# A change to a kernel

A Trainium2 kernel in raw Bass. Each change is traced through the code before it is run; then its result is given, and at the end why.

## The inputs

From the reference program:

~~~python
kernel_name = 'mk_audio_tower_d2_tok_audfeat512_r4_7933b7'
~~~

The reference program's inputs, by name, type and shape:

~~~text
x: float32 [8, 64, 256]
L0_tok_weight: float32 [128, 64, 9]
L0_tok_bias: float32 [128]
L0_attn_w_qkv: float32 [384, 128]
L0_attn_w_proj: float32 [128, 128]
L0_attn_b_proj: float32 [128]
L0_attn_paramR: float32 [1]
L0_ffn_Wg: float32 [128, 16]
L0_ffn_bg: float32 [16]
L0_ffn_We: float32 [16, 128, 128]
L0_ffn_be: float32 [16, 128]
L1_attn_Wq: float32 [512, 128]
L1_attn_Wk: float32 [512, 128]
L1_attn_Wv: float32 [512, 128]
L1_attn_Wo: float32 [128, 512]
L1_ffn_gate_w: float32 [128, 8]
L1_ffn_gate_b: float32 [8]
L1_ffn_w1: float32 [8, 128, 256]
L1_ffn_b1: float32 [8, 256]
L1_ffn_w2: float32 [8, 256, 128]
L1_ffn_b2: float32 [8, 128]
~~~

## The kernel

This version passes the check below. Parts that the changes do not touch are left out, as marked.

~~~python
from contextlib import ExitStack
import numpy as np
import concourse.bass as bass
from concourse import mybir
ALU = mybir.AluOpType
ACT = mybir.ActivationFunctionType
AX = mybir.AxisListType
F32 = mybir.dt.float32
BF16 = mybir.dt.bfloat16
U32 = mybir.dt.uint32
P = 128
B, CIN, L = 8, 64, 256
C, TAPS, PAD = 128, 9, 4
NT = B * L // P
H, DH = 8, 16
NHEAD = B * H
NPIECE = 3
KROWS = NPIECE * DH
QROW = 64
ROWS = QROW + NPIECE
LANES = 4
CHUNK = LANES * L
HALF = CHUNK // 2
EARLY, ATTEND = 7, 6
NCHUNK = DH // LANES
NUNIT = 2 * NHEAD
GUARD = 1e-7
LANE_SCALE = 2.0 ** 31
EXP_EVEN = 0x7F000000
EXP_FLIP = 0x7F800000
ATTN_EPS = 1e-6
LN_EPS = 1e-5
MAGIC = 1.5 * 2.0 ** 23
PI = float(np.float32(np.pi))
HALF_PI = float(np.nextafter(np.float32(np.pi / 2), np.float32(0)))
E0 = 16
H1, D1 = 8, 64
INNER = H1 * D1
E1, F1 = 8, 256
NG = 4
def build(nc, x, conv_w, conv_b, w_qk, w_v, w_proj, b_proj, param_r, gate0_w, gate0_b, exp0_w, exp0_b,
          wq1, wk1, wv1, wo1, gate1_w, gate1_b, w1, b1, w2, b2, neg_mask, ident_in, out):
    with ExitStack() as ctx:
        def sb(name, shape, dt=F32):
            return ctx.enter_context(nc.sbuf_tensor(name, shape, dt))
        def sem(name):
            return ctx.enter_context(nc.semaphore(name))
        pair = [ctx.enter_context(nc.psum_tensor(f"pair{i}", [P, 1024], F32)) for i in range(4)]
        bank = [pair[i // 2][:, (i % 2) * 512:(i % 2 + 1) * 512] for i in range(8)]
        q_dram = nc.dram_tensor("q_pieces", [NPIECE, 2, NHEAD, DH * L], BF16, kind="Internal").ap()
        k_dram = nc.dram_tensor("k_pieces", [NPIECE, NHEAD, DH, 2, L], BF16, kind="Internal").ap()
        ident = sb("ident", [P, P])
        ones = sb("ones", [P, P])
# ... lines 54 to 84 left out
        qk = sb("qk", [P, 2, 2, B * L])
        rest = sb("rest", [P, 2, B * L])
        piece = [[sb(f"piece{p}_{s}", [P, 2, B * L], BF16) for s in range(2)] for p in range(2)]
# ... lines 88 to 140 left out
        LNC = [0]
        def ln_math(dve, nth):
            def step(ins):
                LNC[0] += 1
                ins.then_inc(ln_chain, 1)
                dve.wait_ge(ln_chain, LNC[0])
            dve.wait_ge(stats_done, NT * (nth + 1))
# ... lines 148 to 154 left out
            step(nc.vector.tensor_scalar(v2, v, 1.0 / C, LN_EPS, ALU.mult, ALU.add))
            nc.vector.scalar_tensor_tensor(var, d2, 0.25, v2, ALU.mult, ALU.add).then_inc(ln_var, 1)
            dve.wait_ge(ln_std, nth + 1)
            step(nc.vector.reciprocal(y, sd))
# ... lines 159 to 162 left out
        def ln_sqrt(act, nth):
            act.wait_ge(ln_var, nth + 1)
            nc.scalar.activation(ln[:, 8, :], ln[:, 7, :], ACT.Sqrt).then_inc(ln_std, 1)
        class Turn:
            def __init__(self, name):
                self.norm_ready = sem(name + "_norm_ready")
                self.norm_used = sem(name + "_norm_used")
                self.turned = sem(name + "_turned")
                self.copied = sem(name + "_copied")
                self.t_used = sem(name + "_t_used")
        t2, t5, t6, t7, t8 = (Turn(f"t{n}") for n in (2, 5, 6, 7, 8))
        qkv_done = sem("qkv_done"); qk_taken = sem("qk_taken"); v_taken = sem("v_taken")
        red = sem("red"); hi_done = sem("hi_done"); sub_done = sem("sub_done"); piece_out = [sem(f"piece_out{n}") for n in range(2 * NPIECE)]
        op_in = [sem(f"op_in{i}") for i in range(2)]; op_zero = sem("op_zero"); op_one = sem("op_one"); op_mask = sem("op_mask")
        mm_num = sem("mm_num"); mm_den = sem("mm_den"); sin_done = sem("sin_done")
        num_used = sem("num_used"); den_used = sem("den_used")
        mm_early = sem("mm_early"); early_taken = sem("early_taken"); num_first = sem("num_first"); guard_set = sem("guard_set")
        den8_done = sem("den8_done"); num8_done = sem("num8_done"); scale_done = sem("scale_done")
        den_scaled = sem("den_scaled"); num_scaled = sem("num_scaled"); den_f_done = sem("den_f_done"); den_pair_done = sem("den_pair_done"); num_x_done = sem("num_x_done")
        num_f_done = sem("num_f_done"); rec_done = sem("rec_done")
        ratio_ready = sem("ratio_ready"); sq_done = sem("sq_done"); w4_ready = sem("w4_ready")
        av_done = sem("av_done"); av_copied = sem("av_copied")
        o_chain = sem("o_chain"); proj_done = sem("proj_done"); proj_taken = sem("proj_taken"); h_sum = sem("h_sum")
        g_sum = sem("g_sum"); g_mm = sem("g_mm"); g_chain = sem("g_chain"); g_act = sem("g_act")
        g_idx = sem("g_idx"); g_row = sem("g_row"); g_in = [sem(f"g_in{i}") for i in range(4)]
        g_copied = sem("g_copied"); y_done = sem("y_done"); y_taken = sem("y_taken"); y_sum = sem("y_sum")
        p_done = sem("p_done"); p_act = sem("p_act"); p_dve = sem("p_dve")
        s_done = sem("s_done"); s_max = sem("s_max"); s_exp = sem("s_exp")
        pt_done = sem("pt_done"); pt_copied = sem("pt_copied"); pv_done = sem("pv_done"); o_norm = sem("o_norm")
        rr = sem("rr"); ot_done = sem("ot_done"); ot_copied = sem("ot_copied"); wo_done = sem("wo_done"); wo_sum = sem("wo_sum")
        h_add = sem("h_add")
        l_done = sem("l_done"); l_taken = sem("l_taken"); r_iota = sem("r_iota"); r_chain = sem("r_chain"); r_exp = sem("r_exp")
        wp_ready = sem("wp_ready"); wp_turned = sem("wp_turned"); wp_copied = sem("wp_copied")
        b2_done = sem("b2_done"); h_done = sem("h_done"); hid_ready = sem("hid_ready")
        e_done = sem("e_done"); e_sum = sem("e_sum"); out_done = sem("out_done"); wp_zero = sem("wp_zero")
        def wait(eng, s, value):
            if not isinstance(value, int) or value > 0:
                eng.wait_ge(s, value)
        nW = [0, 0, 0]
        block = ctx.enter_context(nc.Block())
        @block.sync
        def _(sp):
            def load(dst, src, s, k):
                sp.dma_start(dst, src).then_inc(s, 16)
                nW[k] += 16
            cw = conv_w[0:8].rearrange("(j two) c o -> two c j o", two=2)
            load(conv_w_sb[0:CIN, 0:4, :], cw[0], s_w, 0)
            load(conv_w_sb[CIN:P, 0:4, :], cw[1], s_w, 0)
            load(conv_w_sb[0:CIN, 4, :], conv_w[8], s_w, 0)
            load(conv_b_sb[:, :], conv_b.rearrange("(a n) -> a n", a=1).to_broadcast([P, C]), s_w, 0)
            sp.wait_ge(x_clear, 2)
            with sp.Fori(0, B // 2) as it:
                for j in range(2):
                    sp.wait_ge(x_free, it * 2 + j + 1)
                    src = x[bass.ds(it * 2 + j, 1)].rearrange("a c l -> (a c) l")
                    sp.dma_start(xs[j][0:CIN, PAD:PAD + L], src).then_inc(x_in[j], 16)
                    sp.dma_start(xs[j][CIN:P, PAD - 1:PAD - 1 + L], src).then_inc(x_in[j], 16)
            sp.wait_ge(op_zero, 4)
            for j in range(2):
                for s in range(2):
                    sp.dma_start(q_op[j][0:KROWS, s, :], neg_mask).then_inc(op_mask, 16)
            for n in range(2 * NPIECE):
                p, s = n // 2, n % 2
                sp.wait_ge(hi_done, n + 1)
                t = piece[p % 2][s]
                sp.dma_start(q_dram[p, s].rearrange("(b g) (d t) -> (g d) b t", g=H, d=DH),
                             t[:, 0, :].rearrange("p (b t) -> p b t", b=B)).then_inc(piece_out[n], 16)
                sp.dma_start(k_dram[p, :, :, s, :].rearrange("(b g) d t -> (g d) b t", g=H),
                             t[:, 1, :].rearrange("p (b t) -> p b t", b=B)).then_inc(piece_out[n], 16)
            for n in range(2 * NPIECE):
                sp.wait_ge(piece_out[n], 32)
            def load_operands(i, j):
                if not isinstance(i, int):
                    sp.wait_ge(mm_den, i * 6 - 6)
                sp.dma_start(k_op[j][0:KROWS, :, :].rearrange("r s t -> r (s t)"),
                             k_dram[:, bass.ds(i, 1)].rearrange("p i d s t -> p (i d) (s t)")).then_inc(op_in[j], 16)
                sp.dma_start(q_op[j][QROW:QROW + NPIECE, :, :],
                             q_dram[:, :, bass.ds(i, 1), :].rearrange("p s i n -> p s (i n)")).then_inc(op_in[j], 16)
            for j in range(2):
                load_operands(j, j)
            with sp.Fori(1, NHEAD // 2) as it:
                for j in range(2):
                    load_operands(it * 2 + j, j)
            sp.wait_ge(g_idx, 1)
            sp.dma_start(idx_row[0:1, :], idx0[:, 0:1]).then_inc(g_row, 16)
            sp.wait_ge(g_row, 16)
            for i in range(B):
                j = i % 4
                wait(sp, y_sum, 2 * (i - 3))
                e = sp.value_load(idx_row[0:1, i:i + 1], min_val=0, max_val=E0 - 1)
                sp.dma_start(w_sel[j][:, :], exp0_w[bass.ds(e, 1)].rearrange("a d o -> (a d) o")).then_inc(g_in[j], 16)
                sp.dma_start(b_sel[j][:, :], exp0_b[bass.ds(e, 1), :].to_broadcast([P, C])).then_inc(g_in[j], 16)
            sp.wait_ge(e_sum, 1)
            sp.dma_start(out.rearrange("b (u p) c -> p (b u) c", p=P), h[:, :, :]).then_inc(out_done, 16)
            sp.wait_ge(out_done, 16)
        @block.gpsimd
        def _(pool):
            for j in range(2):
                nc.gpsimd.memset(xs[j][:, :], 0.0).then_inc(x_clear, 1)
            nc.gpsimd.memset(v_ext[:, :, :, :], 1.0).then_inc(v_set, 1)
            nc.gpsimd.memset(ones[:, :], 1.0).then_inc(s_ones, 1)
            for j in range(2):
                nc.gpsimd.memset(k_op[j][:, :, :], 0.0).then_inc(op_zero, 1)
                nc.gpsimd.memset(q_op[j][:, :, :], 0.0).then_inc(op_zero, 1)
            pool.wait_ge(op_zero, 4)
            for j in range(2):
                nc.gpsimd.memset(k_op[j][QROW:QROW + NPIECE, :, :], 1.0).then_inc(op_one, 1)
            pool.wait_ge(op_one, 2)
            nc.gpsimd.memset(w_pad[:, :, :], 0.0).then_inc(wp_zero, 1)
            nc.gpsimd.memset(guard_col[:, :], GUARD * LANE_SCALE).then_inc(guard_set, 1)
            nc.gpsimd.iota(iota[:, :, :], pattern=[[0, NT], [1, E1]], base=0, channel_multiplier=0,
                           allow_small_or_imprecise_dtypes=True).then_inc(r_iota, 1)
            def half(dst, src, n):
                return nc.gpsimd.tensor_tensor(dst, src[:, 0:n], src[:, n:2 * n], ALU.mult)
            def quotient(u, par):
                pool.wait_ge(den_used, u * 3 + 3)
                half(den8[:, :], den[par], 2 * L).then_inc(den8_done, 1)
                pool.wait_ge(num_used, u * 3 + 3)
                half(num8[:, :], num[par], 2 * L).then_inc(num8_done, 1)
                pool.wait_ge(scale_done, u + 1)
                pool.wait_ge(den8_done, u + 1)
                nc.gpsimd.tensor_tensor(den8[:, :], den8[:, :], scale_f[:, :], ALU.mult).then_inc(den_scaled, 1)
                pool.wait_ge(num8_done, u + 1)
                nc.gpsimd.tensor_tensor(num8[:, :], num8[:, :], scale_f[:, :], ALU.mult).then_inc(num_scaled, 1)
                pool.wait_ge(den_scaled, u + 1)
                half(den_f[:, :], den8, L).then_inc(den_f_done, 1)
                pool.wait_ge(den_f_done, u + 1)
                wait(pool, rec_done, u)
                half(den_pair[:, :], den_f, P).then_inc(den_pair_done, 1)
                pool.wait_ge(num_scaled, u + 1)
                half(num_f[:, :], num8, L).then_inc(num_f_done, 1)
                pool.wait_ge(num_f_done, u + 1)
                nc.gpsimd.tensor_tensor(num_x[:, :, :], num_f[:, :].rearrange("p (a t) -> p a t", a=2),
                                        den_f[:, :].rearrange("p (a t) -> p a t", a=2)[:, ::-1, :],
                                        ALU.mult).then_inc(num_x_done, 1)
                pool.wait_ge(num_x_done, u + 1)
                pool.wait_ge(rec_done, u + 1)
                wait(pool, sq_done, u - 1)
                nc.gpsimd.tensor_tensor(ratio[par][:, :].rearrange("p (a t) -> p a t", a=2), num_x[:, :, :],
                                        rec_pair[:, :].unsqueeze(1).to_broadcast([P, 2, P]),
                                        ALU.mult).then_inc(ratio_ready, 1)
# ... lines 304 to 309 left out
        def _(act):
            def load(dst, src, s, k):
                act.dma_start(dst, src).then_inc(s, 16)
                nW[k] += 16
            load(ident[:, :], ident_in, s_w2, 1)
# ... lines 315 to 335 left out
            ln_sqrt(act, 0)
            act.wait_ge(s_w2, nW[1])
            with act.Fori(0, B // 2) as it:
                for j in range(2):
                    act.wait_ge(t2.turned, it * 4 + 2 * j + 2)
                    act.wait_ge(t2.t_used, it * 2 + (j + 1))
                    nc.scalar.copy(norm_t[j][:, :], bank[j][:, 0:L]).then_inc(t2.copied, 1)
                for j in range(2):
                    act.wait_ge(qkv_done, it * 4 + 2 * j + 1)
                    nc.scalar.activation(qk[:, 1, :, bass.ds((it * 2 + j) * L, L)],
                                         bank[2 + j][:, :].rearrange("p (s t) -> p s t", s=2),
                                         ACT.Copy, scale=r_col[:, 0:1]).then_inc(qk_taken, 1)
            for n in range(2 * NPIECE):
                p, s = n // 2, n % 2
                src = [[qk[:, 0], qk[:, 1]], [rest, qk[:, 0]], [rest, qk[:, 0]]]
                if p == 0:
                    act.wait_ge(red, 4) if s == 0 else act.wait_ge(qk_taken, B + 1)
                else:
                    act.wait_ge(sub_done, n - 1)
                if p == 2:
                    act.wait_ge(piece_out[s], 32)
                dst = piece[p % 2][s]
                in_ = (qk[:, s] if p == 0 else (rest[:, :, :] if s == 0 else qk[:, 0]))
                nc.scalar.copy(dst[:, :, :], in_).then_inc(hi_done, 1)
            act.wait_ge(s_rpow, 4)
            act.wait_ge(guard_set, 1)
            act.sem_inc(av_copied, 1)
            def squares(u, i, par, j):
                wait(act, w4_ready, u)
                act.wait_ge(ratio_ready, u + 1)
                nc.scalar.activation(score2[:, :], ratio[par][:, :], ACT.Square,
                                     scale=r_pow[:, 3:4]).then_inc(sq_done, 1)
                act.wait_ge(sq_done, u + 1)
                wait(act, av_done, i)
                nc.scalar.activation(weight4[j][:, par, :], score2[:, :], ACT.Square).then_inc(w4_ready, 1)
            def copy_av(i):
                act.wait_ge(av_done, i + 2)
                nc.scalar.copy(o_raw[:, bass.ds(i, 1), :, :].rearrange("p i u d -> p (i u d)"),
                               bank[ATTEND][:, 0:2 * (DH + 1)]).then_inc(av_copied, 1)
            def take_early(u, par, n):
                act.wait_ge(mm_early, u * 4 + (n + 1))
                if n < 2:
                    wait(act, num_first, u)
                    nc.scalar.activation(first_sin[:, n * HALF:(n + 1) * HALF], bank[EARLY],
                                         ACT.Sin).then_inc(early_taken, 1)
                else:
                    wait(act, den8_done, u - 1)
                    nc.scalar.activation(den[par][:, (n - 2) * HALF:(n - 1) * HALF], bank[EARLY], ACT.Identity,
                                         bias=guard_col[:, 0:1], scale=LANE_SCALE).then_inc(early_taken, 1)
            def first_factors(u, par):
                act.wait_ge(early_taken, u * 4 + 2)
                wait(act, num8_done, u - 1)
                nc.scalar.activation(num[par], first_sin, ACT.Identity, bias=guard_col[:, 0:1],
                                     scale=LANE_SCALE).then_inc(num_first, 1)
            def sines(u, par, c):
                act.wait_ge(mm_num, u * 3 + c)
                a = pair[(c - 1 + par) % 2]
                nc.scalar.activation(a[:, :], a[:, :], ACT.Sin).then_inc(sin_done, 1)
# ... lines 394 to 425 left out
            with act.Fori(0, B // 2) as it:
                for j in range(2):
                    act.wait_ge(t5.turned, it * 4 + 2 * j + 2)
                    act.wait_ge(t5.t_used, it * 2 + (j + 1))
                    nc.scalar.copy(norm_t[j][:, :], bank[j][:, 0:L]).then_inc(t5.copied, 1)
            ln_sqrt(act, 1)
            with act.Fori(0, B // 2) as it:
                for j in range(2):
                    act.wait_ge(t6.turned, it * 4 + 2 * j + 2)
                    nc.scalar.copy(all_t[:, bass.ds((it * 2 + j) * L, L)], bank[j][:, 0:L]).then_inc(t6.copied, 1)
            act.wait_ge(g_chain, 3)
            nc.scalar.activation(ex0[:, :], lg0[:, :], ACT.Exp, bias=sm0[:, 1:2], accum_out=sm0[:, 2:3]).then_inc(g_act, 1)
            with act.Fori(0, B // 2) as it:
                for j in range(2):
                    act.wait_ge(t6.t_used, it * 2 + (j + 1))
                    nc.scalar.copy(norm_t[j][:, :], all_t[:, bass.ds((it * 2 + j) * L, L)]).then_inc(g_copied, 1)
            ln_sqrt(act, 2)
            def copy_norm1(b):
                act.wait_ge(t7.turned, b * 2 + 2)
                nc.scalar.copy(norm_t[0][:, :], bank[1][:, 0:L]).then_inc(t7.copied, 1)
            def keep_act(b, z, n):
                act.wait_ge(p_done, b * 6 + (n + 1))
                src = bank[1][:, :]
                if n == 0:
                    nc.scalar.activation(q1[z][:, 0:2, :], src.rearrange("p (a t) -> p a t", a=2), ACT.Copy,
                                         scale=float(D1) ** -0.5).then_inc(p_act, 1)
                elif n == 2:
                    nc.scalar.copy(k1[z][:, 0:2, :], src.rearrange("p (a t) -> p a t", a=2)).then_inc(p_act, 1)
                else:
                    nc.scalar.copy(v1[z][:, 0, :], src).then_inc(p_act, 1)
            def copy_o1(n):
                act.wait_ge(ot_done, n + 1)
                nc.scalar.copy(o1_t[:, :, :], bank[1][:, :].rearrange("p (a t) -> p a t", a=4)).then_inc(ot_copied, 1)
            def act_batch(b, z, first, last):
                for m in range(16):
# ... lines 461 to 482 left out
            with act.Fori(0, B // 2) as it:
                for j in range(2):
                    act.wait_ge(t8.turned, it * 4 + 2 * j + 2)
                    act.wait_ge(t8.t_used, it * 2 + (j + 1))
                    nc.scalar.copy(norm_t[j][:, :], bank[j][:, 0:L]).then_inc(t8.copied, 1)
                    nc.scalar.copy(all_t[:, bass.ds((it * 2 + j) * L, L)], bank[j][:, 0:L]).then_inc(t8.copied, 1)
            act.wait_ge(r_chain, 10)
            nc.scalar.activation(rsm[:, 3, :], rsm[:, 2, :], ACT.Exp).then_inc(r_exp, 1)
# ... lines 491 to 497 left out
        def _(dve):
# ... lines 499 to 502 left out
            with dve.Fori(0, B // 2) as it:
                for k in range(4):
                    n = it * 4 + k
                    dve.wait_ge(conv_done, n + 1)
                    nc.vector.tensor_tensor(h[:, bass.ds(n, 1), :].rearrange("p a c -> p (a c)"), bank[k][:, 0:C],
                                            conv_b_sb[:, :], ALU.add).then_inc(conv_taken, 1)
                    dve.wait_ge(conv_taken, n + 5)
                    nc.vector.bn_stats(stats[:, bass.ds(n, 1), :].rearrange("p a s -> p (a s)"),
                                       h[:, bass.ds(n, 1), :].rearrange("p a c -> p (a c)")).then_inc(stats_done, 1)
            ln_math(dve, 0)
            def normalise(n, k, turn):
                dve.wait_ge(turn.norm_used, n + 1)
                nc.vector.tensor_scalar(norm[k][:, :], h[:, bass.ds(n, 1), :].rearrange("p a c -> p (a c)"),
                                        mean[:, bass.ds(n, 1)], rstd[:, bass.ds(n, 1)],
                                        ALU.subtract, ALU.mult).then_inc(turn.norm_ready, 1)
            dve.wait_ge(s_w2, nW[1])
            for n in range(4):
# ... lines 520 to 524 left out
            def copy_values(it):
                for j in range(2):
                    dve.wait_ge(qkv_done, it * 4 + 2 * j + 2)
                    for u in range(2):
                        nc.vector.tensor_copy(v_ext[:, bass.ds((it * 2 + j) * H, H), u, 0:DH],
                                              bank[4 + j][:, u * C:(u + 1) * C].rearrange("p (g d) -> p g d", g=H)
                                              ).then_inc(v_taken, 1)
            for k in range(4):
                normalise(k, k, t2)
            with dve.Fori(0, B // 2 - 1) as it:
                for k in range(4):
                    normalise(it * 4 + (k + 4), k, t2)
                copy_values(it)
            copy_values(B // 2 - 1)
            dve.wait_ge(qk_taken, B + 1)
            nc.vector.tensor_scalar(rest[:, :, :], qk[:, 1], 1.0 / PI, MAGIC, ALU.mult, ALU.add).then_inc(red, 1)
            dve.wait_ge(red, 1)
            nc.vector.tensor_scalar(rest[:, :, :], rest[:, :, :], MAGIC, -PI, ALU.subtract, ALU.mult).then_inc(red, 1)
            dve.wait_ge(red, 2)
            nc.vector.tensor_tensor(qk[:, 0], qk[:, 1], rest[:, :, :], ALU.add).then_inc(red, 1)
            dve.wait_ge(red, 3)
            nc.vector.tensor_scalar(qk[:, 0], qk[:, 0], HALF_PI, -HALF_PI, ALU.min, ALU.max).then_inc(red, 1)
            dve.wait_ge(red, 4)
            dve.wait_ge(hi_done, 1)
            nc.vector.tensor_tensor(rest[:, :, :], qk[:, 0], piece[0][0][:, :, :], ALU.subtract).then_inc(sub_done, 1)
            dve.wait_ge(hi_done, 2)
            dve.wait_ge(sub_done, 1)
            nc.vector.tensor_tensor(qk[:, 0], qk[:, 1], piece[0][1][:, :, :], ALU.subtract).then_inc(sub_done, 1)
            dve.wait_ge(hi_done, 3)
            nc.vector.tensor_tensor(rest[:, :, :], rest[:, :, :], piece[1][0][:, :, :], ALU.subtract).then_inc(sub_done, 1)
            dve.wait_ge(hi_done, 4)
            dve.wait_ge(sub_done, 2)
            nc.vector.tensor_tensor(qk[:, 0], qk[:, 0], piece[1][1][:, :, :], ALU.subtract).then_inc(sub_done, 1)
            def scale_and_divide(u, part):
                if part == 0:
                    dve.wait_ge(den8_done, u + 1)
                    wait(dve, num_scaled, u)
                    nc.vector.tensor_scalar(scale_f[:, :].bitcast(U32), den8[:, :].bitcast(U32), EXP_EVEN, EXP_FLIP,
                                            ALU.bitwise_and, ALU.bitwise_xor).then_inc(scale_done, 1)
                else:
                    dve.wait_ge(den_pair_done, u + 1)
                    wait(dve, ratio_ready, u)
                    nc.vector.reciprocal(rec_pair[:, :], den_pair[:, :]).then_inc(rec_done, 1)
            def dve_slot(q, k, early):
                u, par = q * 4 + k, k % 2
                for c in range(1, NCHUNK):
                    dve.wait_ge(sin_done, u * 3 + c)
                    dve.wait_ge(num_first, u + 1) if c == 1 else dve.wait_ge(num_used, u * 3 + (c - 1))
                    nc.vector.scalar_tensor_tensor(num[par], pair[(c - 1 + par) % 2][:, :], GUARD, num[par],
                                                   ALU.add, ALU.mult).then_inc(num_used, 1)
                    dve.wait_ge(mm_den, u * 3 + c)
                    dve.wait_ge(early_taken, u * 4 + 4) if c == 1 else dve.wait_ge(den_used, u * 3 + (c - 1))
                    nc.vector.scalar_tensor_tensor(den[par], pair[2][:, :], GUARD, den[par],
                                                   ALU.add, ALU.mult).then_inc(den_used, 1)
                    if c != 2 and not (early and k == 0):
                        scale_and_divide(u - 1, 0 if c == 1 else 1)
# ... lines 581 to 586 left out
            scale_and_divide(NUNIT - 1, 1)
            dve.wait_ge(av_copied, NHEAD + 1)
            nc.vector.tensor_scalar(o_den[:, :, :], o_raw[:, :, :, DH], ATTN_EPS, None, ALU.add).then_inc(o_chain, 1)
            dve.wait_ge(o_chain, 1)
            nc.vector.reciprocal(o_rec[:, :, :], o_den[:, :, :]).then_inc(o_chain, 1)
            dve.wait_ge(o_chain, 2)
            dve.wait_ge(s_late, nW[2])
            def divide(it):
                for k in range(4):
                    j, u = k // 2, k % 2
                    hs = bass.ds((it * 2 + j) * H, H)
                    dve.wait_ge(t5.norm_used, it * 4 + (k + 1))
                    nc.vector.tensor_tensor(norm[k][:, :].rearrange("p (g d) -> p g d", g=H), o_raw[:, hs, u, 0:DH],
                                            o_rec[:, hs, u].unsqueeze(2).to_broadcast([P, H, DH]), ALU.mult
                                            ).then_inc(t5.norm_ready, 1)
            def tile(n):
                return h[:, bass.ds(n, 1), :].rearrange("p a c -> p (a c)")
            def tile_stats(n):
                nc.vector.bn_stats(stats[:, bass.ds(n, 1), :].rearrange("p a s -> p (a s)"), tile(n)).then_inc(stats_done, 1)
            def add_projection(it):
                for k in range(4):
                    dve.wait_ge(proj_done, it * 4 + (k + 1))
                    nc.vector.tensor_tensor(tmp[k][:, :], bank[2 + k][:, 0:C], b_proj_sb[:, :], ALU.add).then_inc(proj_taken, 1)
                for k in range(4):
                    dve.wait_ge(proj_taken, it * 4 + (k + 2))
                    nc.vector.tensor_tensor(tile(it * 4 + k), tmp[k][:, :], tile(it * 4 + k), ALU.add).then_inc(h_sum, 1)
                for k in range(4):
                    dve.wait_ge(h_sum, it * 4 + (k + 1))
                    tile_stats(it * 4 + k)
# ... lines 616 to 624 left out
            dve.wait_ge(t6.copied, B + 1)
            nc.vector.tensor_reduce(tok_sum[:, :], all_t.rearrange("p (b t) -> p b t", b=B), AX.X, ALU.add).then_inc(g_sum, 1)
            dve.wait_ge(g_mm, 1)
            nc.vector.scalar_tensor_tensor(lg0[:, :], bank[6][0:B, 0:E0], 1.0 / L, gate0_b_sb[:, :],
                                           ALU.mult, ALU.add).then_inc(g_chain, 1)
            dve.wait_ge(g_chain, 1)
            nc.vector.tensor_reduce(sm0[:, 0:1], lg0[:, :], AX.X, ALU.max).then_inc(g_chain, 1)
            dve.wait_ge(g_chain, 2)
            nc.vector.tensor_scalar(sm0[:, 1:2], sm0[:, 0:1], -1.0, None, ALU.mult).then_inc(g_chain, 1)
            dve.wait_ge(g_act, 1)
            nc.vector.max(top0[:, :], ex0[:, :]).then_inc(g_chain, 1)
            nc.vector.reciprocal(sm0[:, 3:4], sm0[:, 2:3]).then_inc(g_chain, 1)
            dve.wait_ge(g_chain, 5)
# ... lines 638 to 644 left out
            with dve.Fori(0, 2) as it:
                for half in range(2):
                    for k in range(4):
                        j, n = 2 * half + k // 2, it * 8 + (4 * half + k)
                        dve.wait_ge(g_in[j], it * 32 + 32)
                        dve.wait_ge(y_done, n + 1)
                        nc.vector.tensor_tensor(tmp[k][:, :], bank[2 + k][:, 0:C], b_sel[j][:, :], ALU.add).then_inc(y_taken, 1)
                    for k in range(4):
                        j, n = 2 * half + k // 2, it * 8 + (4 * half + k)
                        dve.wait_ge(y_taken, n + 2)
                        nc.vector.scalar_tensor_tensor(tile(n), tmp[k][:, :], gate_col[:, bass.ds(it * 4 + j, 1)], tile(n),
                                                       ALU.mult, ALU.add).then_inc(y_sum, 1)
                    for k in range(4):
                        n = it * 8 + (4 * half + k)
# ... lines 659 to 661 left out
            def normalise1(b):
                for u in range(2):
                    wait(dve, t7.turned, b * 2 + (u - 1))
                    wait(dve, h_add, b * 2 + (u - 1))
                    nc.vector.tensor_scalar(norm[u][:, :], tile(b * 2 + u), mean[:, bass.ds(b * 2 + u, 1)],
                                            rstd[:, bass.ds(b * 2 + u, 1)],
                                            ALU.subtract, ALU.mult).then_inc(t7.norm_ready, 1)
                for u in range(2):
                    dve.wait_ge(t7.norm_ready, b * 2 + (u + 1))
                    nc.vector.tensor_tensor(tile(b * 2 + u), tile(b * 2 + u), norm[u][:, :], ALU.add).then_inc(h_add, 1)
            def keep_dve(b, z, n):
                dve.wait_ge(p_done, b * 6 + (n + 1))
                src = bank[2][:, :]
                if n == 1:
                    nc.vector.tensor_scalar(q1[z][:, 2:4, :], src.rearrange("p (a t) -> p a t", a=2),
                                            float(D1) ** -0.5, None, ALU.mult).then_inc(p_dve, 1)
                elif n == 3:
                    nc.vector.tensor_copy(k1[z][:, 2:4, :], src.rearrange("p (a t) -> p a t", a=2)).then_inc(p_dve, 1)
                else:
                    nc.vector.tensor_copy(v1[z][:, 1, :], src).then_inc(p_dve, 1)
            def maxima(b, m):
                dve.wait_ge(s_done, b * 16 + (m + 1))
                nc.vector.tensor_reduce(neg_max[:, m:m + 1], bank[4 + m % 2][:, 0:L], AX.X, ALU.max,
                                        negate=True).then_inc(s_max, 1)
            def copy_pt(b, m):
                dve.wait_ge(pt_done, b * 16 + (m + 1))
                wait(dve, pv_done, b * 16 + (m - 1))
                nc.vector.tensor_copy(prob_t[m % 2][:, :, :],
                                      bank[6 - 3 * (m % 2)][:, 0:L].rearrange("p (a t) -> p a t", a=2)
                                      ).then_inc(pt_copied, 1)
            def norm_o(n, u):
                o_ps = bank[7] if u == 0 else bank[0]
                dve.wait_ge(s_exp, n * 8 + 8)
                nc.vector.reciprocal(row_rec[:, 8 * u:8 * u + 8], row_sum[:, 8 * u:8 * u + 8]).then_inc(rr, 1)
                dve.wait_ge(rr, n + 1)
                dve.wait_ge(pv_done, n * 8 + 8)
                wait(dve, ot_done, n)
                nc.vector.tensor_tensor(o1.rearrange("p (g d) -> p g d", g=H1),
                                        o_ps[:, :].rearrange("p (g d) -> p g d", g=H1),
                                        row_rec[:, 8 * u:8 * u + 8].unsqueeze(2).to_broadcast([P, H1, D1]),
                                        ALU.mult).then_inc(o_norm, 1)
            def add_wo(n):
                dve.wait_ge(wo_done, n + 1)
                dve.wait_ge(h_add, n + 1)
                nc.vector.tensor_tensor(tile(n), bank[2][:, 0:C], tile(n), ALU.add).then_inc(wo_sum, 1)
                dve.wait_ge(wo_sum, n + 1)
                nc.vector.bn_stats(stats[:, bass.ds(n, 1), :].rearrange("p a s -> p (a s)"), tile(n)).then_inc(stats_done, 1)
# ... lines 709 to 740 left out
            def keep_logits(it):
                for k in range(4):
                    dve.wait_ge(l_done, it * 4 + (k + 1))
                    nc.vector.tensor_tensor(LG[:, bass.ds(it * 4 + k, 1), :].rearrange("p a e -> p (a e)"),
                                            bank[2 + k][:, 0:E1], gate1_b_sb[:, :], ALU.add).then_inc(l_taken, 1)
# ... lines 746 to 753 left out
            def step(ins):
                cnt[0] += 1
                ins.then_inc(r_chain, 1)
                dve.wait_ge(r_chain, cnt[0])
            def wide(a):
                return a.unsqueeze(2).to_broadcast([P, NT, E1])
# ... lines 760 to 782 left out
            def pad_weights(g):
                dve.wait_ge(wp_turned, g + 1)
                nc.vector.tensor_copy(w_pad[:, :, 0:E1], WT[:, bass.ds(g * 4, 4), :]).then_inc(wp_ready, 1)
            def keep_weights(g):
                dve.wait_ge(wp_turned, g + 2)
                dve.wait_ge(b2_done, g * 4 + 1)
                nc.vector.tensor_copy(w_pad_t[:, :], bank[6][:, 0:P]).then_inc(wp_copied, 1)
            def add_biases(g):
                hg = h[:, bass.ds(g * 4, 4), :]
                dve.wait_ge(b2_done, g * 4 + 5)
                nc.vector.tensor_tensor(hg, bank[7][:, :].rearrange("p (a c) -> p a c", a=4), hg, ALU.add).then_inc(h_add, 1)
# ... lines 794 to 836 left out
            def turn(tile0, j, ks, t, dst=None):
                for u in range(2):
                    pe.wait_ge(t.norm_ready, tile0 + (u + 1))
                    nc.tensor.transpose(bank[j][:, u * P:(u + 1) * P], norm[ks + u][:, :], ident[:, :]).then_inc(t.turned, 1)
# ... lines 841 to 868 left out
            def products(a, j, par, s, c):
                for t in range(2):
                    col = c * CHUNK + t * 512
                    mm = nc.tensor.matmul(pair[a][:, t * 512:(t + 1) * 512], k_op[j][0:ROWS, s, par * P:(par + 1) * P],
                                          q_op[j][0:ROWS, s, col:col + 512], start=True, stop=True)
                return mm
            def attend(i, j, t):
                if t == 0:
                    pe.wait_ge(w4_ready, i * 2 + 2)
                    pe.wait_ge(av_copied, i + 1)
                for kt in range(2):
                    mm = nc.tensor.matmul(bank[ATTEND][:, t * (DH + 1):(t + 1) * (DH + 1)],
                                          weight4[j][:, kt, t * P:(t + 1) * P],
                                          v_ext[:, bass.ds(i, 1), kt, :].rearrange("p a d -> p (a d)"),
                                          start=(kt == 0), stop=(kt == 1))
                if t == 1:
                    mm.then_inc(av_done, 1)
            def early(u, j, par, n):
                wait(pe, early_taken, u * 4 + n)
                nc.tensor.matmul(bank[EARLY], k_op[j][0:ROWS, n // 2, par * P:(par + 1) * P],
                                 q_op[j][0:ROWS, n // 2, (n % 2) * HALF:(n % 2 + 1) * HALF],
                                 start=True, stop=True).then_inc(mm_early, 1)
# ... lines 891 to 970 left out
            def turn_norm1(b):
                wait(pe, ot_copied, b * 2 - 3)
                turn(b * 2, 1, 0, t7)
# ... lines 974 to 991 left out
            def logits(b, z, m):
                u, g = m // 8, m % 8
                r = D1 * (g % 2)
                if m == 0:
                    pe.wait_ge(p_act, b * 3 + 3)
                    pe.wait_ge(p_dve, b * 3 + 3)
                wait(pe, s_exp, b * 16 + (m - 1))
                nc.tensor.matmul(bank[4 + m % 2][:, 0:L], q1[z][r:r + D1, g // 2, u * P:(u + 1) * P],
                                 k1[z][r:r + D1, g // 2, :], start=True, stop=True).then_inc(s_done, 1)
            def turn_prob(b, m):
                pe.wait_ge(s_exp, b * 16 + (m + 1))
                wait(pe, pt_copied, b * 16 + (m - 1))
                for a in range(2):
                    mm = nc.tensor.transpose(bank[6 - 3 * (m % 2)][:, a * P:(a + 1) * P],
                                             prob[m % 2][:, a * P:(a + 1) * P], ident[:, :])
                mm.then_inc(pt_done, 1)
            def values(b, z, m):
                u, g = m // 8, m % 8
                o_ps = bank[7] if u == 0 else bank[0]
                pe.wait_ge(pt_copied, b * 16 + (m + 1))
                if g == 0:
                    wait(pe, o_norm, b * 2 + (u - 1))
                for a in range(2):
                    mm = nc.tensor.matmul(o_ps[:, g * D1:(g + 1) * D1], prob_t[m % 2][:, a, :],
                                          v1[z][:, a, g * D1:(g + 1) * D1], start=(a == 0), stop=(a == 1))
                mm.then_inc(pv_done, 1)
            def turn_o1(n, b, after_inputs):
                pe.wait_ge(o_norm, n + 1)
                if after_inputs:
                    pe.wait_ge(p_act, b * 3 + 3)
                wait(pe, ot_copied, n)
                for a in range(4):
                    mm = nc.tensor.transpose(bank[1][:, a * P:(a + 1) * P], o1[:, a * P:(a + 1) * P], ident[:, :])
                mm.then_inc(ot_done, 1)
            def project_out(n, b, after_inputs):
                pe.wait_ge(ot_copied, n + 1)
                if after_inputs:
                    pe.wait_ge(p_dve, b * 3 + 3)
                wait(pe, wo_sum, n)
                for a in range(4):
                    mm = nc.tensor.matmul(bank[2][:, 0:C], o1_t[:, a, :], wo1_sb[:, a, :], start=(a == 0), stop=(a == 3))
                mm.then_inc(wo_done, 1)
# ... lines 1034 to 1088 left out
            def turn_weights(g):
                pe.wait_ge(wp_ready, g + 1)
                nc.tensor.transpose(bank[6][:, 0:P], w_pad[:, :, :].rearrange("p a e -> p (a e)"), ident[:, :]).then_inc(wp_turned, 1)
            def biases(g, t):
                if t == 0:
                    pe.wait_ge(wp_copied, g + 1)
                    pe.wait_ge(h_add, g + NT)
                else:
                    pe.wait_ge(b2_done, g * 4 + (t + 1))
                nc.tensor.matmul(bank[7][:, t * C:(t + 1) * C], w_pad_t[32 * t:32 * t + E1, :],
                                 b2_sb[32 * t:32 * t + E1, :], start=True, stop=True).then_inc(b2_done, 1)
            def hidden(g, e):
                for f in range(2):
                    n = 2 * e + f
                    wait(pe, hid_ready, g * 16 + n)
                    nc.tensor.matmul(bank[n % 2][:, :], w1_sb[:, e, f * P:(f + 1) * P],
                                     all_t[:, bass.ds(g * 512, 512)], start=True, stop=True).then_inc(h_done, 1)
            def second(g, e):
                pe.wait_ge(hid_ready, g * 16 + (2 * e + 3))
                pe.wait_ge(y_taken, g * 32 + (NT + 4 * (e - 1) + 1))
                for t in range(4):
                    for f in range(2):
                        mm = nc.tensor.matmul(bank[2 + e % 2][:, t * C:(t + 1) * C],
                                              hid[(2 * e + f) % 4][:, t * P:(t + 1) * P], w2_sb[:, 2 * e + f, :],
                                              start=(f == 0), stop=(f == 1))
                mm.then_inc(e_done, 1)
# ... lines 1115 to 1135 left out
_ORDER = ["x", "conv_w", "conv_b", "w_qk", "w_v", "w_proj", "b_proj", "param_r", "gate0_w", "gate0_b", "exp0_w",
          "exp0_b", "wq1", "wk1", "wv1", "wo1", "gate1_w", "gate1_b", "w1", "b1", "w2", "b2", "neg_mask", "ident_in"]
def kernel(x, L0_tok_weight, L0_tok_bias, L0_attn_w_qkv, L0_attn_w_proj, L0_attn_b_proj, L0_attn_paramR, L0_ffn_Wg,
# ... lines 1139 to 1156 left out
    for name in _ORDER:
        a = np.ascontiguousarray(data[name])
        arrays[f"in_{name}"] = a
        args.append(nc.dram_tensor(f"in_{name}", a.shape, mybir.dt.from_np(a.dtype), kind="ExternalInput").ap())
    args.append(nc.dram_tensor("out_0", (B, L, C), F32, kind="ExternalOutput").ap())
# ... lines 1162 to 1165 left out
~~~

## The check

Each version is built for the chip and then run in the instruction-level simulator with its race detector on. The run must end, and the outputs must be finite and agree with the reference within bounds. A version can fail by a data race, a semaphore race, a deadlock, NaN or inf, wrong values, a read of memory that it has not written, or a refusal by the build. The simulator fills memory that was never written with NaN and refuses most reads of bytes that still belong to an earlier tile.

## Change 1, to the kernel above

~~~diff
--- before.py
+++ after.py
@@ -38,6 +38,10 @@
 INNER = H1 * D1
 E1, F1 = 8, 256
 NG = 4
+PIECES = [(0, 1, 0), (1, 1, 0), (0, 0, 0), (0, 1, 1), (0, 0, 1), (0, 0, 2), (0, 1, 2), (1, 0, 0), (1, 1, 1),
+          (1, 0, 1), (1, 0, 2), (1, 1, 2)]
+def made(half, s, p):
+    return PIECES.index((half, s, p)) + 1
 def build(nc, x, conv_w, conv_b, w_qk, w_v, w_proj, b_proj, param_r, gate0_w, gate0_b, exp0_w, exp0_b,
           wq1, wk1, wv1, wo1, gate1_w, gate1_b, w1, b1, w2, b2, neg_mask, ident_in, out):
     with ExitStack() as ctx:
@@ -172,7 +176,8 @@
                 self.t_used = sem(name + "_t_used")
         t2, t5, t6, t7, t8 = (Turn(f"t{n}") for n in (2, 5, 6, 7, 8))
         qkv_done = sem("qkv_done"); qk_taken = sem("qk_taken"); v_taken = sem("v_taken")
-        red = sem("red"); hi_done = sem("hi_done"); sub_done = sem("sub_done"); piece_out = [sem(f"piece_out{n}") for n in range(2 * NPIECE)]
+        red = sem("red"); piece_made = sem("piece_made"); sub_dve = sem("sub_dve"); sub_pool = sem("sub_pool")
+        piece_out = [sem(f"piece_out{n}") for n in range(len(PIECES))]
         op_in = [sem(f"op_in{i}") for i in range(2)]; op_zero = sem("op_zero"); op_one = sem("op_one"); op_mask = sem("op_mask")
         mm_num = sem("mm_num"); mm_den = sem("mm_den"); sin_done = sem("sin_done")
         num_used = sem("num_used"); den_used = sem("den_used")
@@ -195,6 +200,8 @@
         wp_ready = sem("wp_ready"); wp_turned = sem("wp_turned"); wp_copied = sem("wp_copied")
         b2_done = sem("b2_done"); h_done = sem("h_done"); hid_ready = sem("hid_ready")
         e_done = sem("e_done"); e_sum = sem("e_sum"); out_done = sem("out_done"); wp_zero = sem("wp_zero")
+        def tokens(half):
+            return slice(half * B * L // 2, (half + 1) * B * L // 2)
         def wait(eng, s, value):
             if not isinstance(value, int) or value > 0:
                 eng.wait_ge(s, value)
@@ -221,16 +228,19 @@
             for j in range(2):
                 for s in range(2):
                     sp.dma_start(q_op[j][0:KROWS, s, :], neg_mask).then_inc(op_mask, 16)
-            for n in range(2 * NPIECE):
-                p, s = n // 2, n % 2
-                sp.wait_ge(hi_done, n + 1)
+            for n, (half, s, p) in enumerate(PIECES):
+                sp.wait_ge(piece_made, n + 1)
                 t = piece[p % 2][s]
-                sp.dma_start(q_dram[p, s].rearrange("(b g) (d t) -> (g d) b t", g=H, d=DH),
-                             t[:, 0, :].rearrange("p (b t) -> p b t", b=B)).then_inc(piece_out[n], 16)
-                sp.dma_start(k_dram[p, :, :, s, :].rearrange("(b g) d t -> (g d) b t", g=H),
-                             t[:, 1, :].rearrange("p (b t) -> p b t", b=B)).then_inc(piece_out[n], 16)
-            for n in range(2 * NPIECE):
-                sp.wait_ge(piece_out[n], 32)
+                heads = slice(half * NHEAD // 2, (half + 1) * NHEAD // 2)
+                sp.dma_start(q_dram[p, s, heads].rearrange("(b g) (d t) -> (g d) b t", g=H, d=DH),
+                             t[:, 0, tokens(half)].rearrange("p (b t) -> p b t", b=B // 2)).then_inc(piece_out[n], 16)
+                sp.dma_start(k_dram[p, heads, :, s, :].rearrange("(b g) d t -> (g d) b t", g=H),
+                             t[:, 1, tokens(half)].rearrange("p (b t) -> p b t", b=B // 2)).then_inc(piece_out[n], 16)
+            def wait_pieces(which):
+                for n, (half, s, p) in enumerate(PIECES):
+                    if half == which:
+                        sp.wait_ge(piece_out[n], 32)
+            wait_pieces(0)
             def load_operands(i, j):
                 if not isinstance(i, int):
                     sp.wait_ge(mm_den, i * 6 - 6)
@@ -240,6 +250,7 @@
                              q_dram[:, :, bass.ds(i, 1), :].rearrange("p s i n -> p s (i n)")).then_inc(op_in[j], 16)
             for j in range(2):
                 load_operands(j, j)
+            wait_pieces(1)
             with sp.Fori(1, NHEAD // 2) as it:
                 for j in range(2):
                     load_operands(it * 2 + j, j)
@@ -272,6 +283,13 @@
             nc.gpsimd.memset(guard_col[:, :], GUARD * LANE_SCALE).then_inc(guard_set, 1)
             nc.gpsimd.iota(iota[:, :, :], pattern=[[0, NT], [1, E1]], base=0, channel_multiplier=0,
                            allow_small_or_imprecise_dtypes=True).then_inc(r_iota, 1)
+            for half in range(2):
+                for p in range(2):
+                    t = tokens(half)
+                    pool.wait_ge(piece_made, made(half, 1, p))
+                    if p == 0:
+                        pool.wait_ge(red, 4 * half + 3)
+                    nc.gpsimd.tensor_tensor(qk[:, 1, :, t], qk[:, 1, :, t], piece[p][1][:, :, t], ALU.subtract).then_inc(sub_pool, 1)
             def half(dst, src, n):
                 return nc.gpsimd.tensor_tensor(dst, src[:, 0:n], src[:, n:2 * n], ALU.mult)
             def quotient(u, par):
@@ -345,18 +363,15 @@
                     nc.scalar.activation(qk[:, 1, :, bass.ds((it * 2 + j) * L, L)],
                                          bank[2 + j][:, :].rearrange("p (s t) -> p s t", s=2),
                                          ACT.Copy, scale=r_col[:, 0:1]).then_inc(qk_taken, 1)
-            for n in range(2 * NPIECE):
-                p, s = n // 2, n % 2
-                src = [[qk[:, 0], qk[:, 1]], [rest, qk[:, 0]], [rest, qk[:, 0]]]
-                if p == 0:
-                    act.wait_ge(red, 4) if s == 0 else act.wait_ge(qk_taken, B + 1)
-                else:
-                    act.wait_ge(sub_done, n - 1)
+            act.wait_ge(qk_taken, B + 1)
+            for half, s, p in PIECES:
+                if p:
+                    act.wait_ge(sub_pool if s else sub_dve, half * 2 + p)
+                elif s == 0:
+                    act.wait_ge(red, 4 * half + 4)
                 if p == 2:
-                    act.wait_ge(piece_out[s], 32)
-                dst = piece[p % 2][s]
-                in_ = (qk[:, s] if p == 0 else (rest[:, :, :] if s == 0 else qk[:, 0]))
-                nc.scalar.copy(dst[:, :, :], in_).then_inc(hi_done, 1)
+                    act.wait_ge(piece_out[made(half, s, 0) - 1], 32)
+                nc.scalar.copy(piece[p % 2][s][:, :, tokens(half)], qk[:, s, :, tokens(half)]).then_inc(piece_made, 1)
             act.wait_ge(s_rpow, 4)
             act.wait_ge(guard_set, 1)
             act.sem_inc(av_copied, 1)
@@ -537,24 +552,32 @@
                 copy_values(it)
             copy_values(B // 2 - 1)
             dve.wait_ge(qk_taken, B + 1)
-            nc.vector.tensor_scalar(rest[:, :, :], qk[:, 1], 1.0 / PI, MAGIC, ALU.mult, ALU.add).then_inc(red, 1)
-            dve.wait_ge(red, 1)
-            nc.vector.tensor_scalar(rest[:, :, :], rest[:, :, :], MAGIC, -PI, ALU.subtract, ALU.mult).then_inc(red, 1)
-            dve.wait_ge(red, 2)
-            nc.vector.tensor_tensor(qk[:, 0], qk[:, 1], rest[:, :, :], ALU.add).then_inc(red, 1)
-            dve.wait_ge(red, 3)
-            nc.vector.tensor_scalar(qk[:, 0], qk[:, 0], HALF_PI, -HALF_PI, ALU.min, ALU.max).then_inc(red, 1)
-            dve.wait_ge(red, 4)
-            dve.wait_ge(hi_done, 1)
-            nc.vector.tensor_tensor(rest[:, :, :], qk[:, 0], piece[0][0][:, :, :], ALU.subtract).then_inc(sub_done, 1)
-            dve.wait_ge(hi_done, 2)
-            dve.wait_ge(sub_done, 1)
-            nc.vector.tensor_tensor(qk[:, 0], qk[:, 1], piece[0][1][:, :, :], ALU.subtract).then_inc(sub_done, 1)
-            dve.wait_ge(hi_done, 3)
-            nc.vector.tensor_tensor(rest[:, :, :], rest[:, :, :], piece[1][0][:, :, :], ALU.subtract).then_inc(sub_done, 1)
-            dve.wait_ge(hi_done, 4)
-            dve.wait_ge(sub_done, 2)
-            nc.vector.tensor_tensor(qk[:, 0], qk[:, 0], piece[1][1][:, :, :], ALU.subtract).then_inc(sub_done, 1)
+            def reduce_argument(half, step):
+                t = tokens(half)
+                x_in, red_x, turns = qk[:, 1, :, t], qk[:, 0, :, t], rest[:, :, t]
+                if step:
+                    dve.wait_ge(red, 4 * half + step)
+                if step == 0:
+                    ins = nc.vector.tensor_scalar(turns, x_in, 1.0 / PI, MAGIC, ALU.mult, ALU.add)
+                elif step == 1:
+                    ins = nc.vector.tensor_scalar(turns, turns, MAGIC, -PI, ALU.subtract, ALU.mult)
+                elif step == 2:
+                    ins = nc.vector.tensor_tensor(red_x, x_in, turns, ALU.add)
+                else:
+                    ins = nc.vector.tensor_scalar(red_x, red_x, HALF_PI, -HALF_PI, ALU.min, ALU.max)
+                ins.then_inc(red, 1)
+            def subtract(half, p):
+                t = tokens(half)
+                dve.wait_ge(piece_made, made(half, 0, p))
+                nc.vector.tensor_tensor(qk[:, 0, :, t], qk[:, 0, :, t], piece[p][0][:, :, t], ALU.subtract).then_inc(sub_dve, 1)
+            for step in range(4):
+                reduce_argument(0, step)
+            for step in range(4):
+                reduce_argument(1, step)
+                if step in (1, 2):
+                    subtract(0, step - 1)
+            for p in range(2):
+                subtract(1, p)
             def scale_and_divide(u, part):
                 if part == 0:
                     dve.wait_ge(den8_done, u + 1)
~~~

### Trace

1. The hunks in order.
- Module level: adds `PIECES` (12 triples half, s, p) and `made`, which returns index + 1.
- Semaphores: `hi_done` and `sub_done` go. `piece_made`, `sub_dve` and `sub_pool` come, and `piece_out` grows from 6 to 12.
- `tokens(half)`: slice 0:1024 or 1024:2048.
- SP: 12 pairs of half-size DMAs into `q_dram` and `k_dram`, with `wait_pieces(0)` before the first two `load_operands` and `wait_pieces(1)` after them.
- Pool: four in-place subtractions on `qk[:, 1]`.
- ACT: 12 half copies from `qk[:, s]` into `piece`.
- DVE: the argument reduction by halves, and in-place subtractions on `qk[:, 0]`.

2. The order, with `piece_made` values: 1 (0,1,0); 2 (1,1,0); 3 (0,0,0); 4 (0,1,1); 5 (0,0,1); 6 (0,0,2); 7 (0,1,2); 8 (1,0,0); 9 (1,1,1); 10 (1,0,1); 11 (1,0,2); 12 (1,1,2). All 12 combinations occur once. Only ACT increments `piece_made`, and the Trainium skill's PSUM page calls the ScalarE, VectorE and GpSimdE queues strict FIFO, so a value names a definite prefix of copies.

3. Does any wait form a cycle?
- Copies 1 and 2 need only `qk_taken` at B + 1, as before. Copy 3 needs `red` 4, which DVE reaches without ACT.
- Copy 4 needs `sub_pool` 1; Pool needs `piece_made` 1 and `red` 3. Copy 5 needs `sub_dve` 1; DVE needs `piece_made` 3, after steps (1,0) and (1,1), which need only `red`.
- Copy 6 needs `sub_dve` 2, hence `piece_made` 5, and `piece_out[2]` at 32, which SP issues at `piece_made` 3. Copy 7 needs `sub_pool` 2, hence `piece_made` 4, and `piece_out[0]`.
- Copy 8 needs `red` 8: step (1,3) follows `subtract(0, 1)`, which waited for 5. Copy 9 needs `sub_pool` 3, from `piece_made` 2 and `red` 7.
- Copy 10 needs `sub_dve` 3 from `piece_made` 8. Copy 11 needs `sub_dve` 4 from `piece_made` 10, and `piece_out[7]`. Copy 12 needs `sub_pool` 4 from `piece_made` 9, and `piece_out[1]`.
Every wait points at an earlier value. SP stands first behind `op_zero` 4, which Pool gives before its new loop. `guard_set` is also given before that loop. No cycle forms.

4. Does the in-place write of raw `qk[:, 1]` by Pool overtake a reader? The raw readers are ACT's first copy and DVE steps 0 and 2. For half 0 Pool waits `piece_made` 1 and `red` 3, and the third increment is step (0,2). For half 1 `red` counts 5, 6, 7 for steps (1,0), (1,1), (1,2), and Pool waits 7. `pool.wait_ge(red, 4 * half + 3)` closes it for both halves.

5. Pool after Pool: the GPSIMD page warns that consecutive Pool instructions do not order the cores. Each partition here stays on its own core, and the second subtraction waits `piece_made` 4 (half 1: 9), whose copy waited `sub_pool` 1 (3). That same wait also covers ACT's read of the residual before it is overwritten again. The read-after-write is fully ordered.

6. DVE chain. The vector page says DRAIN does not make a same-engine read-after-write safe, so each link is needed.
- Steps 1 to 3 wait `red` 4·half + step: 1, 2, 3 and 5, 6, 7. Step (1,0) has no wait, but touches only half 1 of `rest` and `qk[:, 1]`, while step (0,3) works on half 0 of `qk[:, 0]`.
- `subtract(0, 0)` reads `qk[:, 0]` half 0 from step (0,3); `piece_made` 3 implies `red` 4. `subtract(0, 1)` waits 5, whose copy waited `sub_dve` 1.
- `subtract(1, 0)` waits 8, which implies `red` 8; `subtract(1, 1)` waits 10, which implies `sub_dve` 3.
All links are present.

7. Is `piece[0][s]` overwritten too early at p = 2? Its readers are the p = 0 subtraction and the p = 0 DMA. ACT waits for count 2·half + 2, both subtractions of that half, and for `piece_out[made(half, s, 0) - 1]`: indices 2, 0, 7, 1, each at the full 32 of two DMAs of 16. `piece[1][s]` is written once per half. Both kinds of reader are finished before the overwrite.

8. Values. Formerly the s = 0 residual went to `rest` and the s = 1 residual to `qk[:, 0]`. Now each stays in `qk[:, s]`, and ACT copies `qk[:, s, :, tokens(half)]`. The subtraction operands are the same fp32 and bf16 pairs, so the pieces are unchanged. `qk[:, 0]` is first written by step 2, before copy 3 or 8 reads it. Nothing unwritten is read.

9. Shapes and layout. `heads` is 0:32 or 32:64, which is b 0..3 or 4..7 with g = 8. The tokens are 1024 = 4·256, so `b=B // 2` gives [128, 4, 256] on both sides, with the (g d) merge of the old code. Head 8b + g meets batch b. Each DMA runs 256 contiguous bf16, no row near a descriptor limit.

10. Are DRAM reads ordered? The first `load_operands` read heads 0 and 1, written only by half 0 DMAs: n = 0, 2, 3, 4, 5, 6, all awaited at 32 by `wait_pieces(0)`. Half 1 writes heads 32 to 63, so the bytes are disjoint although the access patterns interleave. Heads 2 onwards come after `wait_pieces(1)`.

11. Attention can now begin while half 1 is still in flight. Can PE or others touch something live? `op_in` at that point implies `sub_dve` 2, so DVE is past `copy_values` and the PSUM banks of qkv are drained; ACT's readers of `bank[2 + j]` ended at `qk_taken`. ACT, Pool and DVE begin their attention work only after their own half 1 code, and ACT's copy 12 implies `sub_pool` 4, `sub_dve` 4 and `red` 8. Only DMAs out of `piece` can still run. Where `num`, `den` and `first_sin` lie is in left-out lines, so an alias on `piece` is not decided here. On the printed lines nothing conflicts.

12. Legality and names. GpSimd reads and writes SBUF only here, with `tensor_tensor` and `ALU.subtract` on fp32 and bf16; no PSUM operand. In Pool the loop variable `half` is rebound by `def half` only after its loop. In DVE the integer `step` precedes the later `def step`. Printed semaphores number about 115 and grow by 7, which with the few hidden ones is under the 256 on the core, of which some are reserved. No printed line still names `hi_done` or `sub_done`.

13. Weighing: no fault was found. The riskiest new access is Pool's overwrite of raw `qk[:, 1]` for half 1 while DVE still computes from it, closed by the wait on `red` 7. Remaining doubt lies in the unseen placement of attention buffers and in how exactly interleaved slices are compared. The forecast is that the version passes.

Verdict before the run: it passes the check (chance of passing: 86 in 100).

### Result

The version passed the check.

## Why change 1 passed

A near version deadlocked:

~~~text
DeadlockException: Deadlock detected!
simulate(): machine quiescent with 46 timeline(s) still parked — deadlock:
  core 0 I-108: parked on SemWait { wait: SyncWait { sync_type: semaphore, id: 147, ant_name: Some("piece_made"), wait_mode: sem_ge_imm, wait_value: Some(7), wait_reg: None }, receive_overhead_ns: 0 }
  core 0 I-2018: parked on SemWait { wait: SyncWait { sync_type: semaphore, id: 147, ant_name: Some("piece_made"), wait_mode: sem_ge_imm, wait_value: Some(9), wait_reg: None }, receive_overhead_ns: 7 }
[cut]
~~~

From that version to this one:

~~~diff
--- before.py
+++ after.py
@@ -39,6 +39,6 @@
 E1, F1 = 8, 256
 NG = 4
-PIECES = [(0, 1, 0), (1, 1, 0), (0, 0, 0), (0, 1, 1), (0, 0, 1), (0, 1, 2), (0, 0, 2), (1, 1, 1), (1, 0, 0),
-          (1, 1, 2), (1, 0, 1), (1, 0, 2)]
+PIECES = [(0, 1, 0), (1, 1, 0), (0, 0, 0), (0, 1, 1), (0, 0, 1), (0, 0, 2), (0, 1, 2), (1, 0, 0), (1, 1, 1),
+          (1, 0, 1), (1, 0, 2), (1, 1, 2)]
 def made(half, s, p):
     return PIECES.index((half, s, p)) + 1
@@ -284,12 +284,10 @@
             nc.gpsimd.iota(iota[:, :, :], pattern=[[0, NT], [1, E1]], base=0, channel_multiplier=0,
                            allow_small_or_imprecise_dtypes=True).then_inc(r_iota, 1)
-            for p in range(2):
-                for half in range(2):
+            for half in range(2):
+                for p in range(2):
                     t = tokens(half)
                     pool.wait_ge(piece_made, made(half, 1, p))
-                    if p == 0 and half == 0:
-                        pool.wait_ge(red, 3)
-                    if p == 0 and half == 1:
-                        pool.wait_ge(red, 7)
+                    if p == 0:
+                        pool.wait_ge(red, 4 * half + 3)
                     nc.gpsimd.tensor_tensor(qk[:, 1, :, t], qk[:, 1, :, t], piece[p][1][:, :, t], ALU.subtract).then_inc(sub_pool, 1)
             def half(dst, src, n):
@@ -369,5 +367,5 @@
             for half, s, p in PIECES:
                 if p:
-                    act.wait_ge(sub_pool if s else sub_dve, (p - 1) * 2 + half + 1)
+                    act.wait_ge(sub_pool if s else sub_dve, half * 2 + p)
                 elif s == 0:
                     act.wait_ge(red, 4 * half + 4)
@@ -577,9 +575,8 @@
             for step in range(4):
                 reduce_argument(1, step)
-                if step == 1:
-                    subtract(0, 0)
-            subtract(1, 0)
-            subtract(0, 1)
-            subtract(1, 1)
+                if step in (1, 2):
+                    subtract(0, step - 1)
+            for p in range(2):
+                subtract(1, p)
             def scale_and_divide(u, part):
                 if part == 0:
~~~

It holds because the waits between ACT, DVE and Pool form no ring. ACT makes the pieces in `PIECES` order, so a wait on `piece_made` needs every earlier copy. DVE runs `subtract(0, 1)` (wait 5) inside the loop, under `if step in (1, 2):`, ahead of `subtract(1, 0)` (wait 8). ACT's `half * 2 + p` asks only `sub_dve` 2 for copy 6, (0, 0, 2). That count is reached without any copy past 5.

In the near version (0, 0, 2) is copy 7, and `(p - 1) * 2 + half + 1` asks `sub_dve` 3. The second and third DVE subtractions there are `subtract(1, 0)`, then `subtract(0, 1)`. The former waits for (1, 0, 0), copy 9, which stands behind copy 7 on ACT. So copy 7 waits for DVE and DVE for copy 9. The message shows `piece_made` waits at 7 and 9, which fits: likely SP at 7 and DVE at 9. Pool's wait at 8 would lie in the cut part.

The deciding rule comes from the code, with the strict FIFO of ScalarE and VectorE queues from the PSUM skill page: no wait may need an instruction queued behind one that depends on it. The overwrites of raw `qk[:, 1]` are kept right by `pool.wait_ge(piece_made, made(half, 1, p))` against ACT's copy and by `pool.wait_ge(red, 4 * half + 3)` against DVE's reads.

On a chip. No chip run of this version is shown, and a pass in the simulator leaves that open.

The trace in hindsight. Step 3 decided it: it followed all 12 copies and found no ring, the very fault of the near version. One phrase in it is false: "`red` 4, which DVE reaches without ACT". DVE first passes `dve.wait_ge(qk_taken, B + 1)`, and ACT's activations increment `qk_taken`; what DVE does not need is any of the 12 copies. The rest recounts correctly: `piece_out` indices 2, 0, 7, 1, half 0 entries 0, 2, 3, 4, 5, 6, and 115 printed semaphores growing by 7. Step 13 ranked the raw overwrite as riskiest, while the near run broke on the ring. Step 11 left open an alias on `piece` in left-out lines, and step 13 how interleaved slices are compared; the pass settles both for the simulator only.

To carry over. When a split reorders in-place work between two in-order engines that count each other's steps, list both queues with their wait values, and check that no wait needs an instruction queued behind one that depends on it.
